# A change to a kernel

A Trainium2 kernel in Tile. Each change is traced through the code before it is run; then its result is given, and at the end why.

## The inputs

The reference program's inputs, by name, type and shape:

~~~text
x: float32 [1, 256, 64, 64]
L0_conv_Wq: float32 [256, 256]
L0_conv_Wk: float32 [256, 256]
L0_conv_Wv: float32 [256, 256]
L0_conv_Wout: float32 [256, 768]
L0_conv_bout: float32 [256]
L1_conv_w_in: float32 [256, 256]
L1_conv_b_in: float32 [256]
L1_conv_dw_w: float32 [256, 1, 3, 3]
L1_conv_dw_b: float32 [256]
L1_conv_ln_g: float32 [256]
L1_conv_ln_b: float32 [256]
L1_conv_w_off: float32 [256, 144]
L1_conv_b_off: float32 [144]
L1_conv_w_mask: float32 [256, 72]
L1_conv_b_mask: float32 [72]
L1_conv_w_out: float32 [256, 256]
L1_conv_b_out: float32 [256]
L1_conv_bn_g: float32 [256]
L1_conv_bn_b: float32 [256]
L1_conv_bn_mean: float32 [256]
L1_conv_bn_var: float32 [256]
L2_attn_wq_w: float32 [256, 256]
L2_attn_wq_b: float32 [256]
L2_attn_wk_w: float32 [256, 256]
L2_attn_wk_b: float32 [256]
L2_attn_wv_w: float32 [256, 256]
L2_attn_wv_b: float32 [256]
L2_attn_wo_w: float32 [256, 256]
L2_attn_wo_b: float32 [256]
L2_attn_wg_w: float32 [1, 1024]
L2_attn_wg_b: float32 [1]
L2_attn_kv_norm_scale: float32 [1, 8, 1, 32, 32]
L2_attn_qk_norm_scale: float32 [1, 8, 1]
L2_ffn_router_w: float32 [8, 256]
L2_ffn_w1: float32 [8, 256, 256]
L2_ffn_b1: float32 [8, 256]
L2_ffn_w2: float32 [8, 256, 256]
L2_ffn_b2: float32 [8, 256]
L3_attn_Wq: float32 [256, 256]
L3_attn_bq: float32 [256]
L3_attn_Wk: float32 [256, 256]
L3_attn_bk: float32 [256]
L3_attn_Wv: float32 [256, 256]
L3_attn_bv: float32 [256]
L3_ffn_Wg: float32 [256, 8]
L3_ffn_bg: float32 [8]
L3_ffn_W1: float32 [8, 256, 1024]
L3_ffn_b1: float32 [8, 1024]
L3_ffn_W2: float32 [8, 1024, 256]
L3_ffn_b2: float32 [8, 256]
~~~

## The kernel

This version passes the check below. Parts that the changes do not touch are left out, as marked.

~~~python
from contextlib import ExitStack
import numpy as np
import concourse.bass as bass
import concourse.tile as tile
from concourse import mybir
from concourse.masks import make_identity
F32 = mybir.dt.float32
BF16 = mybir.dt.bfloat16
I32 = mybir.dt.int32
AF = mybir.ActivationFunctionType
ALU = mybir.AluOpType
AX = mybir.AxisListType
PSUM = bass.MemoryType.PSUM
DRAM = bass.MemoryType.DRAM
P = 128
C = 256
HW = 64
N = HW * HW
NT = N // P
NB = 512
NBLK = N // NB
TPB = NB // P
NH = 8
D = C // NH
NE = 8
PT = 9
GP = NH * PT
PADW = HW + 2
HH = HW // 2
HROWS = HH + 2
VW = HW + 4
WINS = (64, 32, 16)
TR, TCOL = 8, 16
# ... lines 34 to 44 stand in the diff
NPP = _at
PR = {}
_at = 0
for _name, _n in [
    ("b_omp", 3 * GP), ("b_in", C),
    ("b_qkv2", 3 * C), ("qk_scale", NH), ("wg_b", 1), ("wo_b", C),
    ("bv3", C), ("bg3", NE),
    ("ln_g", C), ("ln_b", C), ("b_om", 3 * GP),
]:
    PR[_name] = slice(_at, _at + _n)
    _at += _n
NPR = _at
def bc(ap, axis, n):
    ap = ap.unsqueeze(axis)
    shape = list(ap.shape)
    shape[axis] = n
    return ap.to_broadcast(shape)
class Net:
    def __init__(self, tc, A):
        self.tc, self.nc, self.A = tc, tc.nc, A
        self.w = {}
        self.r = {}
    def constants(self, pool):
        nc = self.nc
        self.ident = pool.tile([P, P], F32, tag="ident", name="ident")
        make_identity(nc, self.ident)
        self.ones_row = pool.tile([1, P], F32, tag="ones_row", name="ones_row")
        nc.gpsimd.memset(self.ones_row, 1.0)
        self.one = pool.tile([P, 1], F32, tag="one", name="one")
        nc.gpsimd.memset(self.one, 1.0)
        self.ones_col = self.one
# ... lines 76 to 79 left out
        nc.gpsimd.affine_select(out=self.grp, in_=self.grp, pattern=[[-8, 16], [0, 8]], base=0,
                                channel_multiplier=1, compare_op=ALU.is_ge, fill=0.0)
        nc.gpsimd.affine_select(out=self.grp, in_=self.grp, pattern=[[8, 16], [0, 8]], base=7,
                                channel_multiplier=-1, compare_op=ALU.is_ge, fill=0.0)
        self.pp = pool.tile([P, NPP], F32, tag="pp", name="pp")
        nc.sync.dma_start(out=self.pp, in_=self.A["pp"])
    def weights(self, pool, names):
        for i, name in enumerate(names):
            src = self.A[name].rearrange("(k p) n -> p k n", p=P)
            w = pool.tile(list(src.shape), F32, tag=name, name=name)
# ... lines 90 to 92 left out
    def rows(self, pool, first, last):
        lo, hi = PR[first].start, PR[last].stop
        pr = pool.tile([P, hi - lo], F32, tag=f"pr_{first}", name="pr")
        self.nc.scalar.dma_start(out=pr, in_=self.A["pr"][lo:hi].partition_broadcast(P))
        for name, at in PR.items():
            if lo <= at.start and at.stop <= hi:
                self.r[name] = pr[:, at.start - lo : at.stop - lo]
    def par(self, name, i=0, n=1):
        at = PP[name].start + i
        return self.pp[:, at : at + n]
    def row(self, name):
        return self.r[name]
    def mm(self, out, pairs):
        for i, (lhsT, rhs) in enumerate(pairs):
            self.nc.tensor.matmul(out, lhsT, rhs, start=(i == 0), stop=(i == len(pairs) - 1))
# ... lines 108 to 116 left out
        with tc.tile_pool(name="gn", bufs=1) as pool:
# ... lines 118 to 129 left out
        with tc.tile_pool(name="gn_ps", bufs=1, space=PSUM) as ps:
# ... lines 131 to 142 left out
    def layer_norm(self, pool, x, out, eps):
        nc = self.nc
        n = x.shape[1]
        st = pool.tile([P, n, 6], F32, tag="ln_st", name="ln_st")
        mv = pool.tile([P, n, 2], F32, tag="ln_mv", name="ln_mv")
        for i in range(n):
            nc.vector.bn_stats(st[:, i, :], x[:, i, :])
            nc.vector.bn_aggr(mv[:, i, :], st[:, i, :])
        r = self.rstd(pool, mv[:, :, 1], eps, "ln_rstd")
        for i in range(n):
            nc.vector.tensor_scalar(out[:, i, :], x[:, i, :], mv[:, i, 0:1], r[:, i : i + 1], ALU.subtract, ALU.mult)
    def to_channels(self, ps_pool, tag, src, dst):
        nc = self.nc
        for k in range(2):
            ps = ps_pool.tile([P, NB], F32, tag=tag, name="tr_ps")
            for i in range(TPB):
                nc.tensor.transpose(ps[:, i * P : (i + 1) * P], src[:, i, k * P : (k + 1) * P], self.ident)
            if k == 0:
                nc.scalar.copy(dst[:, k, :], ps)
            else:
                nc.vector.tensor_copy(dst[:, k, :], ps)
    def consts0(self, pool):
# ... lines 165 to 167 left out
        for h in range(4):
            flat = self.head_at[h * D : (h + 1) * D].rearrange("p a b -> p (a b)")
# ... lines 170 to 173 left out
    def masks0(self, pool, tmp):
        nc = self.nc
        it_i = tmp.tile([P, 1], I32, tag="it_i", name="m_it")
        nc.gpsimd.iota(it_i, pattern=[[0, 1]], base=0, channel_multiplier=1)
        pos = {}
# ... lines 179 to 194 left out
        for ws in WINS:
            nr, ncol = WROWS[ws], WCOLS[ws]
            rows = tmp.tile([P, 3, TR], F32, tag="rows", name="m_rows")
            cols = tmp.tile([P, 2 * ncol + 1, TCOL], F32, tag="cols", name="m_cols")
# ... lines 199 to 207 left out
    def layer0(self, xc, x, xd, done):
        nc, tc = self.nc, self.tc
        mom = self.mom
        with tc.tile_pool(name="l0", bufs=1) as pool:
# ... lines 212 to 214 left out
            S = [pool.tile([P, NT, D], F32, tag=f"S{hf}", name=f"l0_S{hf}") for hf in range(2)]
# ... lines 216 to 220 left out
            with tc.tile_pool(name="l0m", bufs=1) as tmp:
                M = self.masks0(pool, tmp)
            self.consts0(pool)
            with tc.tile_pool(name="l0y", bufs=1) as ypool:
# ... lines 225 to 229 left out
                with (
                    tc.tile_pool(name="l0g", bufs=1) as gpool,
# ... lines 232 to 256 left out
    def project0(self, hf, y, q, k, v, S, wp, ps):
        nc, w = self.nc, self.w
        for dst, base in ((q, 0), (k, C)):
            cols = slice(base + hf * P, base + hf * P + P)
# ... lines 261 to 264 left out
        cols = slice(hf * 2 * P, (hf + 1) * 2 * P)
        for nb in range(NBLK):
            ts = slice(nb * TPB, (nb + 1) * TPB)
            kt4 = wp.tile([P, TPB, P], F32, tag="kt", name="l0_kt")
# ... lines 269 to 285 left out
            p = ps.tile([P, TPB, P], F32, tag="S", name="l0_S_ps", bufs=1)
            for i in range(TPB):
                self.mm(p[:, i, :], [(kt4[:, i, :], v[:, nb * TPB + i, :])])
            for h in range(4):
                hp = slice(h * D, (h + 1) * D)
                (nc.scalar.copy if h % 2 else nc.vector.tensor_copy)(S[hp, ts, :], p[hp, :, hp])
    def norms0(self, q, k, rec, ypool, wp, ps):
# ... lines 293 to 307 left out
        for i in range(NBLK):
            for wi, ws in enumerate(WINS):
# ... lines 310 to 320 left out
                flat = lambda a: a.rearrange("p r x -> p (r x)")
# ... lines 322 to 336 left out
    def half0(self, hf, q, k, v, S, rec, sel, M, bd, x, xd, st, wp, ps):
# ... lines 338 to 343 left out
        add = lambda o, a: nc.gpsimd.tensor_tensor(o, o, a, ALU.add)
# ... lines 345 to 354 left out
        def states(wi, fsum, i, tiles):
            b = bd[wi][i % 2]
            for h in range(4):
                hp = slice(h * D, (h + 1) * D)
# ... lines 359 to 487 left out
        xs = wp.tile([P, 2, NB], F32, tag="xs", name="l0_xs", bufs=1)
        cols = slice(I * NB, (I + 1) * NB)
# ... lines 490 to 516 left out
    def layer1(self, t, xd):
        nc, tc = self.nc, self.tc
        with tc.tile_pool(name="l1", bufs=1) as pool:
# ... lines 520 to 524 left out
            with tc.tile_pool(name="l1g", bufs=3) as gpool:
                mean, r = self.group_scale(gpool, self.mom)
                for i in range(NBLK):
                    xs = gpool.tile([P, 2, TR, HW], F32, tag="xs", name="l1_xs")
# ... lines 529 to 550 left out
        zero = pool.tile([P, 2 * C], F32, tag="zero", name="zero")
        nc.gpsimd.memset(zero, 0.0)
        for at in (0, VW - 2):
# ... lines 554 to 696 left out
                sl = wp.tile([P, 2, 2, HW], F32, tag="sl", name="sl")
# ... lines 698 to 732 left out
                        ps = ps_t.tile([P, 2, C], F32, tag="ps", name="pt_ps")
# ... lines 734 to 748 left out
        with tc.tile_pool(name="l1a_tok", bufs=4, space=PSUM) as ps:
            self.to_tokens(ps, "ps", xc, t)
    def deform(self, xc, ypad, table, pool):
# ... lines 752 to 763 left out
        base = pool.tile([P, 2, T4, GP], F32, tag="base", name="base")
        nc.vector.tensor_copy(base, base_i.rearrange("p c t g q -> p c t (g q)"))
        g_i = pool.tile([P, NH, PT], I32, tag="g_i", name="g_i")
        nc.gpsimd.iota(g_i, pattern=[[1, NH], [0, PT]], base=0, channel_multiplier=0)
# ... lines 768 to 770 left out
        with (
            tc.tile_pool(name="l1aw", bufs=1) as wp,
            tc.tile_pool(name="l1ag", bufs=2) as gpool,
# ... lines 774 to 795 left out
                pos = wp.tile([P, 2, T4, GP], F32, tag="pos", name="pos")
# ... lines 797 to 810 left out
                at = wp.tile([P, T4, GP], F32, tag="at", name="at")
# ... lines 812 to 851 left out
                    sl = wp.tile([P, NB], F32, tag="sl", name="sl", bufs=2)
# ... lines 853 to 865 left out
    def store(self, t, out):
        nc = self.nc
        with (
            self.tc.tile_pool(name="st", bufs=3) as pool,
            self.tc.tile_pool(name="st_ps", bufs=2, space=PSUM) as ps_pool,
# ... lines 871 to 877 left out
        with tc.tile_pool(name="a2", bufs=1) as pool:
# ... lines 879 to 910 left out
        nc, A = self.nc, self.A
# ... lines 912 to 926 left out
        nc.gpsimd.affine_select(out=tri, in_=tri, pattern=[[1, P]], base=0, channel_multiplier=-1,
                                compare_op=ALU.is_ge, fill=0.0)
        return tri
    def attn2_project(self, b, t, A, wg_bd, wp, ps):
        nc, w = self.nc, self.w
        tiles = slice(b * TPB, (b + 1) * TPB)
        pairs = slice(2 * b, 2 * b + 2)
        heads = lambda x: x.rearrange("p t (h d) -> p t h d", d=D)
        of = lambda nm: A[nm].rearrange("p a s h -> p s a h")[:, pairs]
# ... lines 936 to 938 left out
        nT = wp.tile([P, 2, NB], F32, tag="nT", name="a2_nT", bufs=1)
        self.to_channels(ps, "a", n, nT)
        for i in range(TPB):
            ti = b * TPB + i
# ... lines 943 to 978 left out
    def attn2_fac(self, A):
        nc, tc = self.nc, self.tc
        NS, L = NT // 2, 2 * P
# ... lines 982 to 984 left out
        ):
            seg = pool.tile([P, NS], F32, tag="seg", name="a2_seg")
            hot = pool.tile([P, NH], F32, tag="hot", name="a2_hot")
# ... lines 988 to 1017 left out
            ends = pool.tile([P, 4], F32, tag="ends", name="a2_ends")
            nc.vector.tensor_reduce(ends[:, 0:1], g, AX.X, ALU.add)
            nc.vector.tensor_reduce(ends[:, 1:2], s, AX.X, ALU.max)
            one = self.one
# ... lines 1022 to 1054 left out
    def attn2_sum(self, t, A, ked, ones_bd, wp, ps):
# ... lines 1056 to 1058 left out
        before = None
        for u in range(NT // 2):
# ... lines 1061 to 1072 left out
            for pair in range(2):
                s = ps.tile([P, 2, 2, 2, P], F32, tag="s", name="a2_s", bufs=2)
                for m in range(2):
                    for j in range(2):
                        for i in range(2):
                            hp = slice((2 * pair + i) * D, (2 * pair + i + 1) * D)
# ... lines 1079 to 1084 left out
            first = True
            for j in range(2):
                ti = 2 * u + j
                for m in range(2):
                    if before is not None:
                        nc.tensor.matmul(c[:, m, j, :], before[:, m, :], qT[:, m, j, :], start=first, stop=False)
                        first = False
# ... lines 1092 to 1099 left out
                    nxt = wp.tile([P, 2, P], F32, tag="before", name="a2_before", bufs=3)
                    nc.vector.tensor_mul(nxt, state, ones_bd)
                for m in range(2):
                    for h in range(4):
                        hp = slice(h * D, (h + 1) * D)
                        nc.tensor.matmul(c[hp, m, j, :], k[:, j, m * P + h * D : m * P + (h + 1) * D], sms[h // 2][:, h % 2, m, j, :],
                                         start=(before is None and m == 0), stop=(j == 1 and m == 1))
                if before is None:
                    first = False
                before = nxt
            cT = wp.tile([P, 2, 2, P], F32, tag="cT", name="a2_cT")
# ... lines 1111 to 1116 left out
    def attn2_any(self, t):
        nc, tc, w = self.nc, self.tc, self.w
        with tc.tile_pool(name="a2", bufs=1) as pool:
# ... lines 1120 to 1128 left out
            ):
                for b in range(NBLK):
                    tiles = slice(b * TPB, (b + 1) * TPB)
                    cv = ctxt[:, tiles, :].rearrange("p t (h e) -> p (t h) e", e=D)
                    nc.vector.tensor_mul(cv, cv, bc(fac[:, tiles, :].rearrange("p t h -> p (t h)"), 2, D))
                    cT = wp.tile([P, 2, NB], F32, tag="cT", name="cT")
                    self.to_channels(ps, "tr", ctxt[:, tiles, :], cT)
# ... lines 1136 to 1141 left out
    def attn2_chunks(self, t, ctxt, sim, gate):
        nc, tc, w, A = self.nc, self.tc, self.w, self.A
# ... lines 1144 to 1148 left out
        ):
# ... lines 1150 to 1157 left out
            for b in range(NBLK):
                tiles = slice(b * TPB, (b + 1) * TPB)
                n = wp.tile([P, TPB, C], F32, tag="n", name="a2_n", bufs=1)
                self.layer_norm(wp, t[:, tiles, :], n, 1e-5)
                nT = wp.tile([P, 2, NB], F32, tag="nT", name="a2_nT", bufs=1)
# ... lines 1163 to 1201 left out
                for i in range(TPB):
                    before = wp.tile([P, 2, P], F32, tag="before", name="a2_before")
# ... lines 1204 to 1210 left out
                    for m in range(2):
                        self.mm(p[:, m, :], [(v[:, i, m * P : (m + 1) * P], k[:, i, m * P : (m + 1) * P])])
                    nc.vector.tensor_add(state, state, p)
                    own = wp.tile([P, NH, D], F32, tag="own", name="a2_own")
                    for h in range(NH):
                        hs = slice(h * D, (h + 1) * D)
# ... lines 1217 to 1220 left out
                        for j in range(2):
                            self.mm(z_ps[:, j * NB : (j + 1) * NB], [(tri, zf[:, j * NB : (j + 1) * NB])])
# ... lines 1223 to 1225 left out
                        nc.vector.tensor_reduce(own[:, h, :], z, AX.X, ALU.add)
                    nc.vector.tensor_add(c, c, own.rearrange("p h e -> p (h e)"))
    def attn2_scans(self, sim, gate, fac):
        nc, tc = self.nc, self.tc
        with (
            tc.tile_pool(name="a2s", bufs=1) as pool,
            tc.tile_pool(name="a2s_ps", bufs=2, space=PSUM) as ps,
        ):
            rows = []
            for nm, src in (("simT", sim), ("gateT", gate)):
                dst = pool.tile([NH, N], F32, tag=nm, name=nm)
                for b in range(NBLK):
                    p = ps.tile([NH, NB], F32, tag="tr", name="a2s_tr")
                    for i in range(TPB):
                        nc.tensor.transpose(p[:, i * P : (i + 1) * P], src[:, b * TPB + i, :], self.ident)
                    nc.scalar.copy(dst[:, b * NB : (b + 1) * NB], p)
                rows.append(dst)
            s, g = rows
            one = pool.tile([NH, 1], F32, tag="one", name="a2s_one")
            nc.vector.memset(one, 1.0)
            gs = pool.tile([NH, N], F32, tag="gs", name="a2s_gs")
            nc.vector.tensor_tensor_scan(gs, one.to_broadcast([NH, N]), g, 0.0, ALU.mult, ALU.add)
            nc.vector.tensor_scalar_add(gs, gs, 1e-5)
            mx = pool.tile([NH, N], F32, tag="mx", name="a2s_mx")
            nc.vector.tensor_tensor_scan(mx, s, s, -3.4e38, ALU.max, ALU.max)
# ... lines 1251 to 1253 left out
            nc.vector.tensor_sub(decay[:, 1:], mx[:, : N - 1], mx[:, 1:])
            nc.scalar.activation(s, s, AF.Exp)
            nc.scalar.activation(decay, decay, AF.Exp)
            tot = mx
            nc.vector.tensor_tensor_scan(tot, decay, s, 0.0, ALU.mult, ALU.add)
            nc.vector.tensor_scalar_add(tot, tot, 1e-5)
            nc.vector.reciprocal(tot, tot)
            nc.vector.tensor_mul(s, s, tot)
            nc.scalar.activation(s, s, AF.Silu)
            nc.vector.reciprocal(gs, gs)
            nc.vector.scalar_tensor_tensor(s, s, 1.0, gs, ALU.add, ALU.mult)
            p = ps.tile([P, NT, NH], F32, tag="back", name="a2s_back", bufs=1)
# ... lines 1266 to 1368 stand in the diff
        with tc.tile_pool(name="a3", bufs=1) as pool:
            nT = pool.tile([P, 2, N], F32, tag="nT", name="a3_nT")
            kT = pool.tile([P, 2, N], F32, tag="kT", name="a3_kT")
            v = pool.tile([P, NT, C + 1], F32, tag="v", name="a3_v")
            nc.gpsimd.memset(v[:, :, C : C + 1], 1.0)
            big = pool.tile([P, 2, 2, NBLK], F32, tag="big", name="a3_big")
            with (
                tc.tile_pool(name="a3n", bufs=2) as wp,
                tc.tile_pool(name="a3n_ps", bufs=2, space=PSUM) as ps,
            ):
                for b in range(NBLK):
                    cols = slice(b * NB, (b + 1) * NB)
                    n = wp.tile([P, TPB, C], F32, tag="n", name="a3_n")
                    self.layer_norm(wp, t[:, b * TPB : (b + 1) * TPB, :], n, 1e-5)
                    self.to_channels(ps, "tr", n, nT[:, :, cols])
                    for m in range(2):
                        p = ps.tile([P, NB], F32, tag="k", name="a3_k_ps")
                        self.mm(p, [(wq[:, kt, C + m * P : C + (m + 1) * P], nT[:, kt, cols]) for kt in range(2)])
                        nc.scalar.activation(kT[:, m, cols], p, AF.Identity, bias=self.par("bk3", m))
                    nc.vector.tensor_reduce(big[:, 1, :, b : b + 1], kT[:, :, cols], AX.X, ALU.max, apply_absolute_value=True)
                    for i in range(TPB):
                        ti = b * TPB + i
                        p = ps.tile([P, C], F32, tag="v", name="a3_v_ps")
                        self.mm(p, [(nT[:, kt, ti * P : (ti + 1) * P], wq[:, kt, 2 * C :]) for kt in range(2)])
                        nc.vector.tensor_add(v[:, ti, :C], p, self.row("bv3"))
            with (
                tc.tile_pool(name="a3w", bufs=2) as wp,
                tc.tile_pool(name="a3_ps", bufs=1, space=PSUM) as ps,
            ):
                for b in range(NBLK):
                    qT = wp.tile([P, 2, NB], F32, tag="qT", name="a3_qT")
                    for m in range(2):
                        p = ps.tile([P, NB], F32, tag="q", name="a3_q_ps")
                        self.mm(p, [(wq[:, kt, m * P : (m + 1) * P], nT[:, kt, b * NB : (b + 1) * NB]) for kt in range(2)])
                        nc.scalar.activation(qT[:, m, :], p, AF.Identity, bias=self.par("bq3", m))
                    nc.vector.tensor_reduce(big[:, 0, :, b : b + 1], qT, AX.X, ALU.max, apply_absolute_value=True)
                    o = [ps.tile([P, C + 1], F32, tag=f"o{i}", name="a3_o_ps") for i in range(TPB)]
                    def scores(j):
                        p = ps.tile([P, NB], F32, tag="s", name="a3_s_ps", bufs=3)
                        self.mm(p, [(kT[:, m, j * P : (j + 1) * P], qT[:, m, :]) for m in range(2)])
# ... lines 1409 to 1411 left out
                    def values(j, e):
                        for i in range(TPB):
                            nc.tensor.matmul(o[i], e[:, i * P : (i + 1) * P], v[:, j, :], start=(j == 0), stop=(j == NT - 1))
                    e = scores(0)
                    for j in range(NT):
                        nxt = scores(j + 1) if j + 1 < NT else None
                        values(j, e)
                        e = nxt
                    for i in range(TPB):
                        ti = b * TPB + i
# ... lines 1422 to 1428 left out
    def attn3_any(self, t):
        nc, tc, w = self.nc, self.tc, self.w
        wq = w["w_qkv3"]
        with tc.tile_pool(name="a3", bufs=1) as pool:
            nT = pool.tile([P, 2, N], F32, tag="nT", name="a3_nT")
# ... lines 1434 to 1438 left out
            ):
                for b in range(NBLK):
                    cols = slice(b * NB, (b + 1) * NB)
# ... lines 1442 to 1444 left out
                    for m in range(2):
                        p = ps.tile([P, NB], F32, tag="k", name="a3_k_ps")
                        self.mm(p, [(wq[:, kt, C + m * P : C + (m + 1) * P], nT[:, kt, cols]) for kt in range(2)])
                        nc.scalar.activation(kT[:, m, cols], p, AF.Identity, bias=self.par("bk3", m))
                    for i in range(TPB):
                        ti = b * TPB + i
                        p = ps.tile([P, C], F32, tag="v", name="a3_v_ps")
                        self.mm(p, [(nT[:, kt, ti * P : (ti + 1) * P], wq[:, kt, 2 * C :]) for kt in range(2)])
                        nc.vector.tensor_add(v[:, ti, :], p, self.row("bv3"))
            with (
                tc.tile_pool(name="a3w", bufs=2) as wp,
                tc.tile_pool(name="a3_pss", bufs=3, space=PSUM) as ps_s,
                tc.tile_pool(name="a3_pst", bufs=2, space=PSUM) as ps_t,
                tc.tile_pool(name="a3_pso", bufs=2, space=PSUM) as ps_o,
            ):
                for b in range(NBLK):
                    qT = wp.tile([P, 2, NB], F32, tag="qT", name="a3_qT")
                    for m in range(2):
                        p = ps_s.tile([P, NB], F32, tag="s", name="a3_q_ps")
                        self.mm(p, [(wq[:, kt, m * P : (m + 1) * P], nT[:, kt, b * NB : (b + 1) * NB]) for kt in range(2)])
                        nc.scalar.activation(qT[:, m, :], p, AF.Identity, bias=self.par("bq3", m))
                    for i in range(TPB):
                        ti = b * TPB + i
                        s = wp.tile([P, N], F32, tag="s", name="a3_s")
                        mx = wp.tile([P, NBLK], F32, tag="mx", name="a3_mx")
                        for j in range(NBLK):
                            cols = slice(j * NB, (j + 1) * NB)
                            p = ps_s.tile([P, NB], F32, tag="s", name="a3_s_ps")
                            self.mm(p, [(qT[:, m, i * P : (i + 1) * P], kT[:, m, cols]) for m in range(2)])
                            nc.vector.tensor_reduce(mx[:, j : j + 1], p, AX.X, ALU.max)
                            nc.scalar.copy(s[:, cols], p)
                        top = wp.tile([P, 1], F32, tag="top", name="a3_top")
                        nc.vector.tensor_reduce(top, mx, AX.X, ALU.max)
                        nc.vector.tensor_scalar_mul(top, top, -1.0 / 16.0)
                        tot = wp.tile([P, 1], F32, tag="tot", name="a3_tot")
                        nc.scalar.activation(s, s, AF.Exp, bias=top, scale=1.0 / 16.0, accum_out=tot)
                        nc.vector.reciprocal(tot, tot)
                        o = ps_o.tile([P, C], F32, tag="o", name="a3_o_ps")
                        for j in range(NBLK):
                            p = ps_t.tile([P, NB], F32, tag="t", name="a3_t_ps")
                            for kk in range(TPB):
                                at = j * NB + kk * P
                                nc.tensor.transpose(p[:, kk * P : (kk + 1) * P], s[:, at : at + P], self.ident)
# ... lines 1488 to 1491 left out
                                                 start=(j == 0 and kk == 0), stop=(j == NBLK - 1 and kk == TPB - 1))
                        nc.vector.scalar_tensor_tensor(t[:, ti, :], o, tot, t[:, ti, :], ALU.mult, ALU.add)
    def run(self, x, out):
        tc, nc = self.tc, self.nc
        with tc.tile_pool(name="const", bufs=1) as cpool, ExitStack() as left:
            image = ExitStack()
            ipool = image.enter_context(tc.tile_pool(name="img", bufs=1, side="right"))
            xc = ipool.tile([P, 2, N], F32, tag="xc", name="xc")
            for m in range(2):
                (nc.sync, nc.scalar)[m].dma_start(out=xc[:, m, :], in_=x[m * P : (m + 1) * P, :])
# ... lines 1502 to 1507 stand in the diff
                with tc.tile_pool(name="weights1", bufs=1) as wpool:
                    self.rows(wpool, "b_omp", "b_in")
                    self.weights(wpool, ["w_in1", "w_om1p", "w_out1"])
                    self.layer1(t, xd)
                with tc.tile_pool(name="weights2", bufs=1) as wpool:
                    self.rows(wpool, "b_qkv2", "wo_b")
                    self.weights(wpool, ["w_qkv2", "w_o2"])
                    self.attn2(t)
# ... lines 1516 to 1521 stand in the diff
                self.store(t, out)
            self.general(xd, out)
    def general(self, xd, out):
        tc, nc = self.tc, self.nc
        with tc.tile_pool(name="flag", bufs=1) as pool, tc.tile_pool(name="flag_ps", bufs=1, space=PSUM) as ps:
            p = ps.tile([1, 3], F32, tag="p", name="flag_ps")
            self.mm(p, [(self.one, self.flags)])
            f3 = pool.tile([1, 3], F32, tag="f3", name="flag_f3")
            nc.vector.tensor_copy(f3, p)
            nc.vector.tensor_single_scalar(f3[:, 2:3], f3[:, 2:3], 80.0 * 16.0, ALU.is_le)
            nc.vector.tensor_scalar(f3[:, 2:3], f3[:, 2:3], -1.0, 1.0, ALU.mult, ALU.add)
            f = pool.tile([1, 1], F32, tag="f", name="flag_f")
            nc.vector.tensor_reduce(f, f3, AX.X, ALU.add)
            flag = pool.tile([1, 1], I32, tag="flag", name="flag")
            nc.vector.tensor_copy(flag, f)
            up = nc.values_load(flag[0:1, 0:1])
        with tc.If(up > 0), ExitStack() as left:
            with tc.tile_pool(name="gimg", bufs=1, side="right") as ipool:
                xc = ipool.tile([P, 2, N], F32, tag="x", name="g_x")
                nc.sync.dma_start(out=xc, in_=xd.rearrange("m p n -> p m n"))
                tpool = left.enter_context(tc.tile_pool(name="gtok", bufs=1))
                t = tpool.tile([P, NT, C], F32, tag="t", name="g_t")
                with tc.tile_pool(name="gweights1", bufs=1) as wpool:
                    self.rows(wpool, "ln_g", "b_om")
                    self.rows(wpool, "b_in", "b_in")
                    self.weights(wpool, ["w_in1", "w_out1"])
                    self.layer1_any(xc, t)
# ... lines 1549 to 1554 stand in the diff
            self.moe(t, 3, 1024, False)
            self.store(t, out)
def lay_out(i):
    i = {k: np.asarray(v) for k, v in i.items()}
    cat = np.concatenate
    cols = lambda a: a.reshape(-1, P).T
    w_om = cat([i["L1_conv_w_off"], i["L1_conv_w_mask"]], 1)
# ... lines 1562 to 1567 stand in the diff
        "w_out0": i["L0_conv_Wout"].T,
        "w_in1": i["L1_conv_w_in"],
        "w_om1": w_om,
        "w_om1p": w_om[:, by_point],
        "w_out1": i["L1_conv_w_out"],
        "w_qkv2": cat([i["L2_attn_wq_w"].T, i["L2_attn_wk_w"].T, i["L2_attn_wv_w"].T], 1),
        "w_o2": i["L2_attn_wo_w"].T,
        "w_r2": i["L2_ffn_router_w"].T,
        "w_qkv3": cat([i["L3_attn_Wq"], i["L3_attn_Wk"], i["L3_attn_Wv"]], 1),
        "w_g3": i["L3_ffn_Wg"],
# ... lines 1578 to 1589 stand in the diff
        "bout0": cols(i["L0_conv_bout"]), "dw_w": dw, "dw_b": cols(i["L1_conv_dw_b"]),
# ... lines 1591 to 1598 stand in the diff
        "ln_g": i["L1_conv_ln_g"], "ln_b": i["L1_conv_ln_b"],
        "b_om": b_om, "b_omp": b_om[by_point],
        "b_qkv2": cat([i["L2_attn_wq_b"], i["L2_attn_wk_b"], i["L2_attn_wv_b"]]),
        "qk_scale": i["L2_attn_qk_norm_scale"].reshape(-1), "wg_b": i["L2_attn_wg_b"],
        "bv3": i["L3_attn_bv"], "bg3": i["L3_ffn_bg"], "b_in": i["L1_conv_b_in"], "wo_b": i["L2_attn_wo_b"],
    }
    a["pr"] = cat([pr[k] for k in PR])
    return {k: np.ascontiguousarray(v) for k, v in a.items()}
def kernel(**inputs):
    import concourse.bacc as bacc
    from concourse.bass_utils import run_bass_kernel_spmd
    arrays = lay_out(inputs)
    arrays["x"] = np.ascontiguousarray(np.asarray(inputs["x"]).reshape(C, N))
    nc = bacc.Bacc("TRN2", target_bir_lowering=False, num_devices=1)
    A = {}
    feed = {}
    for name, a in arrays.items():
        A[name] = nc.dram_tensor(f"in_{name}", a.shape, mybir.dt.from_np(a.dtype), kind="ExternalInput").ap()
        feed[f"in_{name}"] = a
    out = nc.dram_tensor("out_0", (C, N), F32, kind="ExternalOutput").ap()
    with tile.TileContext(nc) as tc:
        Net(tc, A).run(A["x"], out)
    r = run_bass_kernel_spmd(nc, [feed], core_ids=[0])
    return r.results[0]["out_0"].reshape(1, C, HW, HW)
~~~

## The check

Each version is built for the chip and then run in the instruction-level simulator with its race detector on. The run must end, and the outputs must be finite and agree with the reference within bounds. A version can fail by a data race, a semaphore race, a deadlock, NaN or inf, wrong values, a read of memory that it has not written, or a refusal by the build. The simulator fills memory that was never written with NaN and refuses most reads of bytes that still belong to an earlier tile. Tile gives a tile its slot at its first write; tiles of one tag take their slots in the order in which the code first writes them, while other ready work may be reordered; a deadlock over slots is found when the kernel is built. The race detector takes semaphore waits and drains, with what follows from them, as order. Queue order serves between TensorE's matmuls and transposes, except in the row-tile case below; on another engine it does not order a compute instruction's write after an earlier compute instruction's read, whatever the distance. It also counts as data races, when nothing orders them, two engines on one PSUM bank and 32-partition quadrant, reads included; two matmuls from different row tiles of one tiling mode into one bank and quadrant; and two Pool instructions in which different Q7 cores both read or both write the same 16 partitions, the cores being counted from each operand's start partition. A wait on an engine's compute instruction covers its earlier compute instructions. Most reads of SBUF or PSUM bytes last written under another tensor's name are refused, padding included.

## Change 1, to the kernel above

~~~diff
--- before.py
+++ after.py
@@ -34,11 +34,13 @@
 WROWS = {64: 4, 32: 2, 16: 1}
 WCOLS = {64: 2, 32: 1, 16: 1}
 NPOS = 34 * P
+MT = 2 * P
+NTILE = 2 * N // MT + NE - 1
 PP = {}
 _at = 0
 for _name, _n in [
     ("bout0", 2), ("dw_w", 18), ("dw_b", 2), ("ln_g", 2), ("ln_b", 2), ("b_out", 2), ("bn_g", 2), ("bn_b", 2), ("bn_mean", 2),
-    ("bn_var", 2), ("f2_b1", 2 * NE), ("bq3", 2), ("bk3", 2), ("f3_b1", 8 * NE),
+    ("bn_var", 2), ("bq3", 2), ("bk3", 2),
 ]:
     PP[_name] = slice(_at, _at + _n)
     _at += _n
@@ -1266,103 +1268,221 @@
             for i in range(NT):
                 nc.tensor.transpose(p[:, i, :], s[:, i * P : (i + 1) * P], self.ident[:NH, :NH])
             nc.vector.tensor_copy(fac, p)
-    def top2(self, pool, lg):
+    def moe_consts(self, pool):
         nc = self.nc
-        S = [P, NT, NE]
-        it_i = pool.tile([P, NE], I32, tag="it_i", name="it_i")
-        nc.gpsimd.iota(it_i, pattern=[[1, NE]], base=0, channel_multiplier=0)
-        it = pool.tile([P, NE], F32, tag="it", name="it")
-        nc.vector.tensor_copy(it, it_i)
-        ms, hots = [], []
+        self.all_one = pool.tile([P, P], F32, tag="all_one", name="all_one")
+        nc.gpsimd.memset(self.all_one, 1.0)
+        self.before = pool.tile([P, P], F32, tag="before", name="before")
+        nc.gpsimd.affine_select(out=self.before, in_=self.all_one, pattern=[[1, P]], base=-1,
+                                channel_multiplier=-1, compare_op=ALU.is_ge, fill=0.0)
+        i = pool.tile([P, NTILE], I32, tag="count_i", name="count_i")
+        nc.gpsimd.iota(i, pattern=[[1, NTILE]], base=0, channel_multiplier=0)
+        self.count = pool.tile([P, NTILE], F32, tag="count", name="count")
+        nc.vector.tensor_copy(self.count, i)
+        self.base = pool.tile([P, NE], F32, tag="base", name="base")
+        nc.vector.tensor_scalar_mul(self.base, self.count[:, :NE], float(N))
+    def top2(self, pool, lg, hot, w):
+        nc = self.nc
+        it = self.count[:, :NE]
+        ms = []
         for r in range(2):
-            m = pool.tile([P, NT], F32, tag=f"m{r}", name=f"top_m{r}")
+            m = pool.tile([P, TPB], F32, tag=f"m{r}", name=f"top_m{r}")
             nc.vector.tensor_reduce(m, lg, AX.X, ALU.max)
-            key = pool.tile(S, F32, tag="key", name="top_key")
+            key = pool.tile([P, TPB, NE], F32, tag="key", name="top_key")
             nc.vector.tensor_tensor(key, lg, bc(m, 2, NE), ALU.is_equal)
-            nc.vector.scalar_tensor_tensor(key, key, -float(NE), bc(it, 1, NT), ALU.mult, ALU.add)
-            first = pool.tile([P, NT], F32, tag="first", name="top_first")
+            nc.vector.scalar_tensor_tensor(key, key, -float(NE), bc(it, 1, TPB), ALU.mult, ALU.add)
+            first = pool.tile([P, TPB], F32, tag="first", name="top_first")
             nc.vector.tensor_reduce(first, key, AX.X, ALU.min)
-            hot = pool.tile(S, F32, tag=f"hot{r}", name=f"top_hot{r}")
-            nc.vector.tensor_tensor(hot, key, bc(first, 2, NE), ALU.is_equal)
+            nc.vector.tensor_tensor(hot[:, r], key, bc(first, 2, NE), ALU.is_equal)
             if r == 0:
-                rest = pool.tile(S, F32, tag="rest", name="top_rest")
-                nc.vector.scalar_tensor_tensor(rest, hot, -3e38, lg, ALU.mult, ALU.add)
+                rest = pool.tile([P, TPB, NE], F32, tag="rest", name="top_rest")
+                nc.vector.scalar_tensor_tensor(rest, hot[:, 0], -3e38, lg, ALU.mult, ALU.add)
                 lg = rest
             ms.append(m)
-            hots.append(hot)
-        e = pool.tile([P, NT], F32, tag="e", name="top_e")
+        e = pool.tile([P, TPB], F32, tag="e", name="top_e")
         nc.vector.tensor_sub(e, ms[1], ms[0])
         nc.scalar.activation(e, e, AF.Exp)
-        w1 = pool.tile([P, NT], F32, tag="w1", name="top_w1")
-        nc.vector.tensor_scalar_add(w1, e, 1.0)
-        nc.vector.reciprocal(w1, w1)
-        nc.vector.tensor_mul(e, e, w1)
-        nc.vector.tensor_mul(hots[0], hots[0], bc(w1, 2, NE))
-        nc.vector.tensor_mul(hots[1], hots[1], bc(e, 2, NE))
-        nc.vector.tensor_add(hots[0], hots[0], hots[1])
-        return hots[0]
+        one = pool.tile([P, TPB], F32, tag="w1", name="top_w1")
+        nc.vector.tensor_scalar_add(one, e, 1.0)
+        nc.vector.reciprocal(w[:, 0], one)
+        nc.vector.tensor_mul(w[:, 1], e, w[:, 0])
+    def route(self, b, t, S, L, residual, wp, ps):
+        nc = self.nc
+        wr = self.w["w_r2" if L == 2 else "w_g3"]
+        tiles = slice(b * TPB, (b + 1) * TPB)
+        n = wp.tile([P, TPB, C], F32, tag="n", name="f_n", bufs=3)
+        self.layer_norm(wp, t[:, tiles, :], n, 1e-5)
+        if residual:
+            nc.gpsimd.tensor_tensor(t[:, tiles, :], t[:, tiles, :], n, ALU.add)
+        nT = wp.tile([P, 2, NB], F32, tag="nT", name="f_nT")
+        self.to_channels(ps, "tr", n, nT)
+        p = ps.tile([P, TPB, NE], F32, tag="lg", name="f_lg_ps")
+        for i in range(TPB):
+            self.mm(p[:, i, :], [(nT[:, kt, i * P : (i + 1) * P], wr[:, kt, :]) for kt in range(2)])
+        lg = wp.tile([P, TPB, NE], F32, tag="lg", name="f_lg")
+        if L == 2:
+            nc.vector.tensor_copy(lg, p)
+        else:
+            nc.vector.tensor_add(lg, p, bc(self.row("bg3"), 1, TPB))
+        hot = S["hot"][:, :, tiles, :]
+        self.top2(wp, lg, hot, S["w"][:, :, tiles])
+        both = wp.tile([P, TPB, NE], F32, tag="both", name="f_both")
+        nc.vector.tensor_add(both, hot[:, 0], hot[:, 1])
+        cum = wp.tile([P, TPB + 1, NE], F32, tag="cum", name="f_cum")
+        if b == 0:
+            nc.vector.memset(cum[:, 0, :], 0.0)
+        else:
+            nc.vector.tensor_copy(cum[:, 0, :], S["cum"][:, TPB, :])
+        for i in range(TPB):
+            nc.vector.tensor_add(cum[:, i + 1, :], cum[:, i, :], both[:, i, :])
+        S["cum"] = cum
+        pos = ps.tile([P, TPB, NE], F32, tag="pos", name="f_pos_ps")
+        flat = lambda a: a.rearrange("p i e -> p (i e)")
+        self.mm(flat(pos), [(self.before, flat(both)), (self.all_one, flat(cum[:, :TPB, :]))])
+        at = wp.tile([P, TPB, NE], F32, tag="at", name="f_at")
+        nc.vector.tensor_add(at, pos, bc(self.base, 1, TPB))
+        sl = wp.tile([P, 2, TPB, NE], F32, tag="sl", name="f_sl")
+        nc.vector.tensor_tensor(sl, hot, bc(at, 1, 2), ALU.mult)
+        slot = S["place"][:, :, tiles]
+        nc.vector.tensor_reduce(slot, sl, AX.X, ALU.add)
+        nc.vector.tensor_copy(S["slot"][:, :, tiles], slot)
+        for i in range(TPB):
+            for r in range(2):
+                nc.gpsimd.indirect_dma_start(
+                    out=self.xs[:, :], in_=n[:, i, :], in_offset=None,
+                    out_offset=bass.IndirectOffsetOnAxis(ap=S["slot"][:, r, b * TPB + i : b * TPB + i + 1], axis=0),
+                )
+    def tile_table(self, pool, S, ps):
+        nc = self.nc
+        tl = lambda shape, tag, dt=F32: pool.tile([P] + shape, dt, tag=tag, name="f_" + tag)
+        c_ps = ps.tile([P, NE], F32, tag="lg", name="f_cnt_ps")
+        self.mm(c_ps, [(self.all_one, S["cum"][:, TPB, :])])
+        ci = tl([NE], "ci", I32)
+        nc.vector.tensor_copy(ci, c_ps)
+        nc.vector.tensor_single_scalar(ci, ci, MT - 1, ALU.add)
+        nc.vector.tensor_single_scalar(ci, ci, MT.bit_length() - 1, ALU.arith_shift_right)
+        cnt = tl([NE], "cnt")
+        nc.vector.tensor_copy(cnt, ci)
+        ends = tl([NE], "ends")
+        nc.vector.tensor_copy(ends[:, 0:1], cnt[:, 0:1])
+        for e in range(1, NE):
+            nc.vector.tensor_add(ends[:, e : e + 1], ends[:, e - 1 : e], cnt[:, e : e + 1])
+        last = tl([1], "last")
+        nc.vector.tensor_scalar_add(last, ends[:, NE - 1 : NE], -1.0)
+        tau = tl([NTILE], "tau")
+        nc.vector.tensor_scalar(tau, self.count, last, None, ALU.min)
+        past = tl([NTILE, NE], "past")
+        nc.vector.tensor_tensor(past, bc(ends, 1, NTILE), bc(tau, 2, NE), ALU.is_le)
+        ex = tl([NTILE], "ex")
+        nc.vector.tensor_reduce(ex, past, AX.X, ALU.add)
+        nc.vector.tensor_tensor(past, past, bc(cnt, 1, NTILE), ALU.mult)
+        skip = tl([NTILE], "skip")
+        nc.vector.tensor_reduce(skip, past, AX.X, ALU.add)
+        nc.vector.tensor_sub(tau, tau, skip)
+        nc.vector.tensor_scalar_mul(tau, tau, float(MT))
+        nc.vector.scalar_tensor_tensor(tau, ex, float(N), tau, ALU.mult, ALU.add)
+        nc.vector.tensor_scalar_mul(ex, ex, float(P))
+        tab = tl([2, NTILE], "tab", I32)
+        nc.vector.tensor_copy(tab[:, 0, :], ex)
+        nc.vector.tensor_copy(tab[:, 1, :], tau)
+        nc.vector.tensor_sub(ends, ends, cnt)
+        nc.vector.tensor_scalar_mul(ends, ends, float(MT))
+        nc.vector.tensor_sub(ends, ends, self.base)
+        flat = S["hot"].rearrange("p r i e -> p (r i) e")
+        nc.vector.tensor_tensor(flat, flat, bc(ends, 1, 2 * NT), ALU.mult)
+        move = tl([2 * NT], "move")
+        nc.vector.tensor_reduce(move, flat, AX.X, ALU.add)
+        place = S["place"].rearrange("p r i -> p (r i)")
+        nc.vector.tensor_add(place, place, move)
+        nc.vector.tensor_copy(S["slot"].rearrange("p r i -> p (r i)"), place)
+        return tab
+    def experts(self, L, hidden, tab, wp, ps):
+        nc, A = self.nc, self.A
+        KH = hidden // P
+        NI = MT // P
+        why = "worked out from counts of tokens"
+        def load(i):
+            e = nc.values_load(tab[0:1, 0, i : i + 1], engines=[mybir.EngineType.SP], min_val=0, max_val=(NE - 1) * P,
+                               skip_runtime_bounds_check_because=why)
+            row = nc.values_load(tab[0:1, 1, i : i + 1], engines=[mybir.EngineType.SP], min_val=0, max_val=NE * N - MT,
+                                 skip_runtime_bounds_check_because=why)
+            x = wp.tile([P, NI, C], F32, tag="x", name="f_x")
+            nc.sync.dma_start(out=x, in_=self.xs[bass.ds(row, MT), :].rearrange("(i p) c -> p i c", p=P))
+            w1 = wp.tile([P, 2 * hidden + KH], F32, tag="w1", name="f_w1")
+            nc.sync.dma_start(out=w1, in_=A[f"f{L}_w1"][bass.ds(e, P), :])
+            w2 = wp.tile([P, KH * C + C], F32, tag="w2", name="f_w2")
+            nc.sync.dma_start(out=w2, in_=A[f"f{L}_w2"][bass.ds(e, P), :])
+            return x, w1, w2
+        def turn(x):
+            p = ps.tile([P, 2, MT], F32, tag="x", name="f_x_ps", bufs=2)
+            for k in range(2):
+                for i in range(NI):
+                    nc.tensor.transpose(p[:, k, i * P : (i + 1) * P], x[:, i, k * P : (k + 1) * P], self.ident)
+            xT = wp.tile([P, 2, MT], F32, tag="xT", name="f_xT")
+            nc.vector.tensor_copy(xT, p)
+            return xT
+        def first(xT, w1):
+            h = wp.tile([P, KH, MT], F32, tag="h", name="f_h")
+            for m in range(KH):
+                if m % 2 == 0:
+                    p = ps.tile([P, 2, MT], F32, tag="h", name="f_h_ps", bufs=3)
+                q = p[:, m % 2, :]
+                self.mm(q, [(w1[:, kt * hidden + m * P : kt * hidden + (m + 1) * P], xT[:, kt, :]) for kt in range(2)])
+                nc.scalar.activation(h[:, m, :], q, AF.Gelu, bias=w1[:, 2 * hidden + m : 2 * hidden + m + 1])
+            return h
+        def second(i, h, w2):
+            p = ps.tile([P, NI, C], F32, tag="y", name="f_y_ps", bufs=2)
+            y = wp.tile([P, NI, C], F32, tag="y", name="f_y")
+            for k in range(NI):
+                self.mm(p[:, k, :], [(h[:, m, k * P : (k + 1) * P], w2[:, m * C : (m + 1) * C]) for m in range(KH)])
+            nc.vector.tensor_tensor(y, p, bc(w2[:, KH * C :], 1, NI), ALU.add)
+            nc.sync.dma_start(out=self.ys[i * MT : (i + 1) * MT, :].rearrange("(i p) c -> p i c", p=P), in_=y)
+        ld = {i: load(i) for i in range(2)}
+        xT = turn(ld[0][0])
+        done = None
+        for i in range(NTILE):
+            if i + 2 < NTILE:
+                ld[i + 2] = load(i + 2)
+            _, w1, w2 = ld.pop(i)
+            h = first(xT, w1)
+            if i + 1 < NTILE:
+                xT = turn(ld[i + 1][0])
+            if done is not None:
+                second(*done)
+            done = (i, h, w2)
+        second(*done)
+    def combine(self, ti, t, S, wp):
+        nc = self.nc
+        for r in range(2):
+            y = wp.tile([P, C], F32, tag=f"g{r}", name="f_g", bufs=3)
+            nc.gpsimd.indirect_dma_start(
+                out=y[:, :], out_offset=None, in_=self.ys[:, :],
+                in_offset=bass.IndirectOffsetOnAxis(ap=S["slot"][:, r, ti : ti + 1], axis=0),
+            )
+            nc.vector.scalar_tensor_tensor(t[:, ti, :], y, S["w"][:, r, ti : ti + 1], t[:, ti, :], ALU.mult, ALU.add)
     def moe(self, t, L, hidden, residual):
-        nc, tc, A = self.nc, self.tc, self.A
-        KH = hidden // P
-        wr = self.w["w_r2" if L == 2 else "w_g3"]
-        b1 = "f2_b1" if L == 2 else "f3_b1"
-        with (
-            tc.tile_pool(name=f"f{L}", bufs=1) as pool,
-            tc.tile_pool(name=f"f{L}e", bufs=2) as ep,
-        ):
-            nT = pool.tile([P, 2, N], F32, tag="nT", name="f_nT")
-            lg = pool.tile([P, NT, NE], F32, tag="lg", name="f_lg")
-            b2 = pool.tile([NE, C], F32, tag="b2", name="f_b2")
-            nc.sync.dma_start(out=b2, in_=A[f"f{L}_b2"])
+        tc = self.tc
+        with tc.tile_pool(name=f"f{L}", bufs=1) as pool:
+            S = {
+                "w": pool.tile([P, 2, NT], F32, tag="w", name="f_w"),
+                "hot": pool.tile([P, 2, NT, NE], F32, tag="hot", name="f_hot"),
+                "place": pool.tile([P, 2, NT], F32, tag="place", name="f_place"),
+                "slot": pool.tile([P, 2, NT], I32, tag="slot", name="f_slot"),
+            }
             with (
                 tc.tile_pool(name=f"f{L}n", bufs=2) as wp,
                 tc.tile_pool(name=f"f{L}n_ps", bufs=2, space=PSUM) as ps,
             ):
                 for b in range(NBLK):
-                    tiles = slice(b * TPB, (b + 1) * TPB)
-                    n = wp.tile([P, TPB, C], F32, tag="n", name="f_n")
-                    self.layer_norm(wp, t[:, tiles, :], n, 1e-5)
-                    if residual:
-                        nc.gpsimd.tensor_tensor(t[:, tiles, :], t[:, tiles, :], n, ALU.add)
-                    self.to_channels(ps, "tr", n, nT[:, :, b * NB : (b + 1) * NB])
-                    p = ps.tile([P, TPB, NE], F32, tag="lg", name="f_lg_ps")
-                    for i in range(TPB):
-                        at = slice((b * TPB + i) * P, (b * TPB + i + 1) * P)
-                        self.mm(p[:, i, :], [(nT[:, kt, at], wr[:, kt, :]) for kt in range(2)])
-                    if L == 2:
-                        nc.vector.tensor_copy(lg[:, tiles, :], p)
-                    else:
-                        nc.vector.tensor_add(lg[:, tiles, :], p, bc(self.row("bg3"), 1, TPB))
-            comb = self.top2(pool, lg)
+                    self.route(b, t, S, L, residual, wp, ps)
+                tab = self.tile_table(pool, S, ps)
             with (
-                tc.tile_pool(name=f"f{L}h", bufs=2) as hp,
-                tc.tile_pool(name=f"f{L}_ps1", bufs=3, space=PSUM) as ps1,
-                tc.tile_pool(name=f"f{L}_ps2", bufs=3, space=PSUM) as ps2,
+                tc.tile_pool(name=f"f{L}e", bufs=3) as wp,
+                tc.tile_pool(name=f"f{L}e_ps", bufs=1, space=PSUM) as ps,
             ):
-                for i in range(NT):
-                    p = ps1.tile([NE, P], F32, tag="h", name="f_cT_ps")
-                    nc.tensor.transpose(p, comb[:, i, :], self.ident)
-                    cT = hp.tile([NE, P], F32, tag="cT", name="f_cT")
-                    nc.scalar.copy(cT, p)
-                    o = ps2.tile([P, C], F32, tag="o", name="f_b_ps")
-                    self.mm(o, [(cT, b2)])
-                    nc.vector.tensor_add(t[:, i, :], t[:, i, :], o)
-                for e in range(NE):
-                    w1 = ep.tile([P, 2, hidden], F32, tag="w1", name="f_w1")
-                    nc.sync.dma_start(out=w1, in_=A[f"f{L}_w1"][e].rearrange("(k p) h -> p k h", p=P))
-                    w2 = ep.tile([P, KH, C], F32, tag="w2", name="f_w2")
-                    nc.scalar.dma_start(out=w2, in_=A[f"f{L}_w2"][e].rearrange("(k p) d -> p k d", p=P))
-                    for b in range(NBLK):
-                        h = hp.tile([P, KH, NB], F32, tag="h", name="f_h")
-                        for m in range(KH):
-                            p = ps1.tile([P, NB], F32, tag="h", name="f_h_ps")
-                            self.mm(p, [(w1[:, kt, m * P : (m + 1) * P], nT[:, kt, b * NB : (b + 1) * NB]) for kt in range(2)])
-                            nc.scalar.activation(h[:, m, :], p, AF.Gelu, bias=self.par(b1, e * KH + m))
-                        for i in range(TPB):
-                            o = ps2.tile([P, C], F32, tag="o", name="f_o_ps")
-                            self.mm(o, [(h[:, m, i * P : (i + 1) * P], w2[:, m, :]) for m in range(KH)])
-                            ti = b * TPB + i
-                            nc.vector.scalar_tensor_tensor(t[:, ti, :], o, comb[:, ti, e : e + 1], t[:, ti, :], ALU.mult, ALU.add)
+                self.experts(L, hidden, tab, wp, ps)
+                for ti in range(NT):
+                    self.combine(ti, t, S, wp)
     def attn3(self, t):
         nc, tc, w = self.nc, self.tc, self.w
         wq = w["w_qkv3"]
@@ -1502,6 +1622,13 @@
             self.constants(cpool)
             dpool = left.enter_context(tc.tile_pool(name="imgd", bufs=1, space=DRAM))
             xd = dpool.tile([2, P, N], F32, tag="xd", name="xd")
+            self.xs = dpool.tile([NE * N, C], F32, tag="xs", name="xs")
+            self.ys = dpool.tile([NTILE * MT, C], F32, tag="ys", name="ys")
+            zero = ipool.tile([P, 4 * C], F32, tag="zero", name="zero")
+            nc.gpsimd.memset(zero, 0.0)
+            for k in range(NE):
+                part = self.xs[k * N : (k + 1) * N, :].rearrange("(a p r) c -> p a (r c)", p=P, r=4)
+                nc.scalar.dma_start(out=part, in_=bc(zero, 1, N // (4 * P)))
             self.layer0(xc, x, xd, image.close)
             with tc.tile_pool(name="tok", bufs=1) as tpool:
                 t = tpool.tile([P, NT, C], F32, tag="t", name="t")
@@ -1516,6 +1643,7 @@
                 with tc.tile_pool(name="weights3", bufs=1) as wpool:
                     self.rows(wpool, "bv3", "bg3")
                     self.weights(wpool, ["w_r2", "w_qkv3", "w_g3"])
+                    self.moe_consts(wpool)
                     self.moe(t, 2, 256, True)
                     self.attn3(t)
                     self.moe(t, 3, 1024, False)
@@ -1549,6 +1677,7 @@
             wpool = left.enter_context(tc.tile_pool(name="gweights2", bufs=1))
             self.rows(wpool, "b_qkv2", "bg3")
             self.weights(wpool, ["w_qkv2", "w_o2", "w_r2", "w_qkv3", "w_g3"])
+            self.moe_consts(wpool)
             self.attn2_any(t)
             self.moe(t, 2, 256, True)
             self.attn3_any(t)
@@ -1562,6 +1691,9 @@
     b_om = cat([i["L1_conv_b_off"], i["L1_conv_b_mask"]])
     at = np.arange(2 * GP).reshape(NH, PT, 2).transpose(2, 1, 0).reshape(-1)
     by_point = cat([at, 2 * GP + np.arange(GP).reshape(NH, PT).T.reshape(-1)])
+    split = lambda w: w.reshape(NE, -1, P, w.shape[-1]).transpose(0, 2, 1, 3).reshape(NE * P, -1)
+    first = lambda w, b: cat([split(w), b.reshape(NE, -1, P).transpose(0, 2, 1).reshape(NE * P, -1)], 1)
+    second = lambda w, b: cat([split(w), np.repeat(b, P, 0)], 1)
     a = {
         "w_qk0": cat([i["L0_conv_Wq"].T, i["L0_conv_Wk"].T], 1),
         "w_kv0": cat([i["L0_conv_W" + a][h * P : (h + 1) * P].T for h in range(2) for a in "kv"], 1),
@@ -1578,12 +1710,10 @@
         "kvn_ed": i["L2_attn_kv_norm_scale"].reshape(NH, D, D).transpose(0, 2, 1).reshape(-1),
         "kvn_de": i["L2_attn_kv_norm_scale"].reshape(NH * D, D),
         "wg": i["L2_attn_wg_w"].reshape(D, D),
-        "f2_w1": i["L2_ffn_w1"],
-        "f2_w2": i["L2_ffn_w2"],
-        "f2_b2": i["L2_ffn_b2"],
-        "f3_w1": i["L3_ffn_W1"],
-        "f3_w2": i["L3_ffn_W2"],
-        "f3_b2": i["L3_ffn_b2"],
+        "f2_w1": first(i["L2_ffn_w1"], i["L2_ffn_b1"]),
+        "f2_w2": second(i["L2_ffn_w2"], i["L2_ffn_b2"]),
+        "f3_w1": first(i["L3_ffn_W1"], i["L3_ffn_b1"]),
+        "f3_w2": second(i["L3_ffn_W2"], i["L3_ffn_b2"]),
     }
     dw = i["L1_conv_dw_w"].reshape(2, P, PT).transpose(1, 0, 2).reshape(P, 2 * PT)
     pp = {
@@ -1591,8 +1721,7 @@
         "ln_g": cols(i["L1_conv_ln_g"]), "ln_b": cols(i["L1_conv_ln_b"]), "b_out": cols(i["L1_conv_b_out"]),
         "bn_g": cols(i["L1_conv_bn_g"]), "bn_b": cols(i["L1_conv_bn_b"]),
         "bn_mean": cols(i["L1_conv_bn_mean"]), "bn_var": cols(i["L1_conv_bn_var"]),
-        "f2_b1": cols(i["L2_ffn_b1"]), "bq3": cols(i["L3_attn_bq"]), "bk3": cols(i["L3_attn_bk"]),
-        "f3_b1": cols(i["L3_ffn_b1"]),
+        "bq3": cols(i["L3_attn_bq"]), "bk3": cols(i["L3_attn_bk"]),
     }
     a["pp"] = cat([pp[k] for k in PP], 1)
     pr = {
~~~

### Trace

1. The diff by hunk.
- Constants: `MT` = 256, `NTILE` = 2·4096/256 + 7 = 39; `f2_b1` and `f3_b1` leave `PP`.
- `moe_consts`, `top2`, `route`, `tile_table`, `experts`, `combine`, `moe`: new SBUF tags, PSUM tags `tr`, `lg`, `pos`, `x`, `h`, `y`, indirect scatters into `xs`, gathers from `ys`, register-addressed loads on SP.
- `run`: DRAM tiles `xs` [32768, 256] and `ys` [9984, 256], a `zero` tile in `ipool`, eight zeroing DMAs.
- Two calls of `moe_consts`.
- `lay_out`: weights and biases packed per expert; the `pp` list shrinks in step with `PP`.

2. Layouts. `first` gives rows e·128+p with columns kt·hidden+h and KH bias columns: width 2·hidden+KH, the shape of `w1`. `second` gives KH·C + C columns, the shape of `w2`. The slices in `first` and `second` of `experts` match. `ex` is multiplied by P, so `bass.ds(e, P)` selects rows e·128 onward.

3. Zeroing. `part` is "(a p r) c -> p a (r c)" with a = 4096/512 = 8, and `bc(zero, 1, 8)` is [128, 8, 1024]. Shapes agree and every row of `xs` is written under its own name before any load. `zero` adds 4 KiB per partition to `ipool`; the total of layer 0 cannot be formed because its allocations are left out.

4. Constants. `before`: value = −1 − p + f ≥ 0, so `before[p, f]` = 1 for f > p. As lhsT, out[m] sums rows k < m: a strict prefix. `base` = e·4096. `count` is 0..38.

5. Are the slots of `route` unique? pos[m, i, e] = Σ_{k<m} both[k, i, e] + Σ_k cum[k, i, e]; `cum[:, i]` holds all earlier token tiles per partition. For b = 0, i = 0, the first token of expert 3 gets 3·4096 + 0. For b = 7, i = 3 the largest position is 4095, since a token picks an expert once. Slots are distinct and below 32768. `cum` has two slots: block b reads `S["cum"]` of b−1 while writing the other slot, and block b−2's tile has had its last reader. That rotation closes.

6. PSUM in the route phase: `tr` [128, 512] fp32 one bank × 2, `lg` × 2, `pos` × 2: six banks; `c_ps` reuses `lg`. In the experts phase `x`, `h`, `y` are each 512 fp32, one bank: 2 + 3 + 2 = 7 of 8. Two groups share an `h` bank: group m = 0 ends before m = 1 starts with `start=True`, which clears bits and leaves data. The Gelu reading `p[:, 0]` and the matmul writing `p[:, 1]` touch one tile, and Tile serializes two engines on it. GpSimd touches only SBUF and DRAM.

7. SBUF in `f3e`, hidden = 1024, KH = 8, per slot: `x` 2048 B, `w1` 8224 B, `w2` 9216 B, `xT` 2048 B, `h` 8192 B, `y` 2048 B, `g0`, `g1` 1024 B each; about 33 KiB × 3 ≈ 100 KiB, plus `t` at 32 KiB and the weights. That is far from 208 KiB.

8. `tile_table`. `ci` = (count + 255) >> 8; `arith_shift_right` acts on an int32 tile. With counts of 1024 each, cnt = 4, ends = 4, 8, …, 32, last = 31. Tile 5: past = 1 for e = 0, ex = 1, skip = 4, row = 4096 + 256. Tiles 32 to 38 clamp to tau = 31 and repeat it; their `ys` rows 8192 onward are written and unused. `move` = (ends − cnt)·256 − base turns a slot in `xs` into a row of `ys`; the highest is below 39·256. The overwrite of `S["slot"]` follows the scatters' reads of it as offset operand; whether the builder tracks that operand is not in the printed lines.

9. Slots of `w2`: is a slot free when `load(i+2)` needs one? The pool `f{L}e` has `bufs=3`. By hand:
- Before the loop: loads 0 and 1 take two `w2` slots.
- i = 0: `load(2)` takes the third; `first(0)`; `turn(1)`; `done` is None, so no `second`.
- i = 1: `load(3)` writes `x`(3), `w1`(3), `w2`(3). `x`(0) was released by `turn(0)`, `w1`(0) by `first(0)`. `w2`(3) needs the slot of `w2`(0), whose readers are in `second(0, …)`, written later in this same trip.
So four `w2` tiles are live in program order on three slots.

10. Does that close a cycle? `second(0)` needs `h`(0), `w2`(0), PSUM `y`, SBUF `y`(0), then `nc.sync.dma_start(out=self.ys…)`. The release of `w2`(0) waits for the matmuls and `tensor_tensor(y, p, bc(w2[:, KH * C :]…))`, not for the store. None of these depends on `w2`(3). Tiles of one tag are first written in code order, and `h`(1), `xT`(2), which the code writes ahead of `second(0)`, need only loads 1 and 2, which have slots. Tile may reorder ready work, so the matmuls of `second(0)` are scheduled while the `w2`(3) DMA waits.

11. The SP queue. Suppose the `w2`(3) DMA stands on SP ahead of the `ys` store of tile 0. For its slot it waits on TensorE and VectorE, and those need loads issued earlier. The store follows. `y` has three slots: `y`(3) needs store 0, which comes long before. At i = 20, `w2`(22) waits on `second(19)`, which needs `y`(19), freed by store 16, issued three trips earlier. At i = 36 the last load, 38, waits on `second(35)`; the same pattern holds. No cycle forms; the shortage only delays the prefetch.

12. `values_load` on SP reads `tab`, allocated in the outer `pool`, live until `moe` ends. `tab[:, 0]` and `tab[:, 1]` are written before. 78 register loads per call, four calls; the Trainium skill does not say how many registers SP holds.

13. DRAM order. The scatters name all of `self.xs[:, :]`, the loads a dynamic slice of it; `combine` names all of `ys` after 39 stores cover rows 0 to 9983. Both are pool tiles, so Tile tracks them. The second `moe` call finds stale finite rows of layer 2 in `xs`; they feed only unused rows. The Trainium skill (DMA: Bandwidth & Descriptors) requires unique indices within one scatter, which step 5 gives.

14. Values. `w[:, 0]` = 1/(1+e), `w[:, 1]` = e/(1+e); `combine` adds w·(FFN + b2) for both choices, the same sum as the removed `comb` terms. `n` is read by the scatters after `layer_norm`, with three slots.

15. Weighing. No fault is certain from the printed lines. Possible ones, in order of being met: a refusal at build over space, registers or a new operand form; a slot deadlock over `w2`; a race on `S["slot"]`. The riskiest new access is the write of `w2`(i+2) into the slot of `w2`(i−1), closed because nothing that `second` depends on (`h`, `w2`(i−1), the `y` slots, earlier loads and stores) waits for `w2`(i+2). The forecast is a pass, with moderate confidence.

Verdict before the run: it passes the check (chance of passing: 50 in 100).

### Result

The version passed the check.

## Why change 1 passed

A near version produced NaN or inf:

~~~text
NonfiniteError: xs_84 has 3840 nan elements, 5.859375%
~~~

From that version to this one (the hunks that bear on the fault; 7 others are left out):

~~~diff
--- before.py
+++ after.py
@@ -1611,5 +1624,10 @@
             xd = dpool.tile([2, P, N], F32, tag="xd", name="xd")
             self.xs = dpool.tile([NE * N, C], F32, tag="xs", name="xs")
-            self.ys = dpool.tile([NE * N, C], F32, tag="ys", name="ys")
+            self.ys = dpool.tile([NTILE * MT, C], F32, tag="ys", name="ys")
+            zero = ipool.tile([P, 4 * C], F32, tag="zero", name="zero")
+            nc.gpsimd.memset(zero, 0.0)
+            for k in range(NE):
+                part = self.xs[k * N : (k + 1) * N, :].rearrange("(a p r) c -> p a (r c)", p=P, r=4)
+                nc.scalar.dma_start(out=part, in_=bc(zero, 1, N // (4 * P)))
             self.layer0(xc, x, xd, image.close)
             with tc.tile_pool(name="tok", bufs=1) as tpool:
~~~

The easiest place to break is the load `nc.sync.dma_start(out=x, in_=self.xs[bass.ds(row, MT), :]…)`. `tile_table` rounds each expert's count up with `ci + (MT - 1)` and a shift. An expert's last tile therefore reads 256 rows, though the scatters in `route` fill only as many as it has tokens.

The rule comes from the check and the near version's message: memory never written holds NaN, and here a read of such rows of `xs` stops the run. The lines that keep it right are `nc.gpsimd.memset(zero, 0.0)` and the eight `nc.scalar.dma_start(out=part, …)`. Each covers 8·128·4 = 4096 rows, so together they write all 32768 rows of `xs`.

The near version lacks these lines. Its message counts 3840 NaN at 5.859375%, which makes a view of 65536 elements, MT × C. That is 3840/256 = 15 rows that no token filled. The message does not name the instruction; it is likely this load, on a tile holding 241 tokens.

`ys` at `NTILE * MT` = 9984 rows is fully written by the 39 stores before `combine` gathers from it. With finite padding rows, their results land only in `ys` rows that no slot names; whether unwritten bytes in those rows would do harm on a chip was not run. The pass settles nothing about the chip.

The trace in hindsight. Step 3 decided it: "every row of `xs` is written under its own name before any load". Step 8 ran only counts of 1024, a multiple of 256, so it never met the partly filled tile that needs the zeroing. Step 15 ranked `w2` as the riskiest access, while the near run failed on `xs`.

Step 3's space for layer 0 rested on left-out lines. Steps 8 and 12 left builder behaviour open, and step 13 assumed Tile orders the indirect and register-addressed DRAM accesses. The pass settles these for the check: space and the 78 register loads per call were accepted, four `w2` tiles on three slots gave no deadlock, and no race was reported on `S["slot"]` or `xs`.

To carry over. When a change scatters tokens into a DRAM buffer and reads it back in fixed-size tiles whose count is rounded up, run a count that is not a multiple of the tile. Then find the line that writes the padding rows under the buffer's own name before the first load.
